# Cross-attention group loop re-pipelined across head groups, with the per-group weight load split in two

A Trainium2 kernel in raw Bass, reviewed for correctness before it was run.

## The reference

~~~python
import numpy as np
import jax
import jax.numpy as jnp
def _softmax(x, axis=-1):
    return jax.nn.softmax(x, axis=axis)
def _gelu(x):
    return jax.nn.gelu(x, approximate=True)
def _silu(x):
    return jax.nn.silu(x)
def _sigmoid(x):
    return jax.nn.sigmoid(x)
def _layernorm(x, axis=-1, eps=1e-05):
    m = jnp.mean(x, axis=axis, keepdims=True)
    v = jnp.var(x, axis=axis, keepdims=True)
    return (x - m) / jnp.sqrt(v + eps)
def _scatter_add(tgt, idx, src, axis=0):
    return tgt.at[idx].add(src)
def _segment_sum(src, seg, n):
    return jax.ops.segment_sum(src, seg, n)
kernel_name = 'mk_decoder_postln_d1_seqx_r4_0e3bf9'
def setup_inputs(seed: int=0):
    np.random.seed(seed)
    _w = jnp.asarray
    def _rec_inputs():
        import jax
        import jax.numpy as jnp
        _rk = jax.random.key(seed)
        x = 7.22e-05 + 1 * jax.random.normal(jax.random.fold_in(_rk, 1), (8, 112, 512), jnp.float32)
        _lenS = 112 - jax.random.randint(jax.random.fold_in(_rk, 7), (8,), 0, max(1, 112 // 4) + 1, jnp.int32)
        _lenS2 = 375 - jax.random.randint(jax.random.fold_in(_rk, 8), (8,), 0, max(1, 375 // 4) + 1, jnp.int32)
        _ctx_512P = jax.random.normal(jax.random.fold_in(_rk, 11), (8, 16, 128), jnp.float32)
        _ctx_512c = jax.random.dirichlet(jax.random.fold_in(_rk, 511), 0.3 * jnp.ones((16,), jnp.float32), (8, 375))
        _ctx_512t = jnp.einsum('bsk,bkd->bsd', _ctx_512c, _ctx_512P)
        _ctx_512t = _ctx_512t * jax.lax.rsqrt(jnp.mean(jnp.square(_ctx_512t)) + 1e-12) * 0.953939
        ctx_512 = -0.000514642 + 1.00011 * (_ctx_512t + 0.3 * jax.random.normal(jax.random.fold_in(_rk, 611), (8, 375, 128), jnp.float32))
        return (x, ctx_512)
    x, ctx_512 = _rec_inputs()
    def _L0_attn_setup():
        import jax, jax.numpy as jnp
        import numpy as np
        import math
        DIM = 512
        NH = 16
        Q_RANK = 384
        KV_RANK = 128
        D_NOPE = 128
        D_ROPE = 64
        D_V = 128
        EPS = 1e-06
        B, S = (2, 512)
        THETA = 10000.0
        def _rms_norm(x, w):
            return x * jax.lax.rsqrt(jnp.mean(x * x, axis=-1, keepdims=True) + EPS) * w
        def _rope_cos_sin(seq_len, d):
            inv_freq = 1.0 / THETA ** (jnp.arange(0, d, 2, dtype=jnp.float32) / d)
            t = jnp.arange(seq_len, dtype=jnp.float32)
            freqs = jnp.outer(t, inv_freq)
            return (jnp.cos(freqs), jnp.sin(freqs))
        def _apply_rope(x, cos, sin):
            x1 = x[..., 0::2]
            x2 = x[..., 1::2]
            c = cos[None, :, None, :]
            s = sin[None, :, None, :]
            o1 = x1 * c - x2 * s
            o2 = x1 * s + x2 * c
            return jnp.stack([o1, o2], axis=-1).reshape(x.shape)
        if __name__ == '__main__':
            inp = setup_inputs()
            y = jax.jit(reference)(**inp)
            print(y.shape, y.dtype)
        key = jax.random.key(seed)
        ks = jax.random.split(key, 10)
        sd = 0.02
        return {'x': jax.random.normal(ks[0], (B, S, DIM), dtype=jnp.float32), 'wq_down': jax.random.normal(ks[1], (Q_RANK, DIM), dtype=jnp.float32) * sd, 'wq_up': jax.random.normal(ks[2], (NH * D_NOPE, Q_RANK), dtype=jnp.float32) * sd, 'wq_rope': jax.random.normal(ks[3], (NH * D_ROPE, Q_RANK), dtype=jnp.float32) * sd, 'q_norm_w': jnp.ones((Q_RANK,), dtype=jnp.float32), 'wkv_down': jax.random.normal(ks[4], (KV_RANK, DIM), dtype=jnp.float32) * sd, 'kv_norm_w': jnp.ones((KV_RANK,), dtype=jnp.float32), 'wkv_up': jax.random.normal(ks[5], (NH * (D_NOPE + D_V), KV_RANK), dtype=jnp.float32) * sd, 'wk_rope': jax.random.normal(ks[6], (D_ROPE, DIM), dtype=jnp.float32) * sd, 'wo': jax.random.normal(ks[7], (DIM, NH * D_V), dtype=jnp.float32) * sd}
    _L0_attn_all = _L0_attn_setup()
    _L0_attn_in = {k: v for k, v in _L0_attn_all.items() if k in ('wq_down', 'wq_up', 'wq_rope', 'q_norm_w', 'wkv_down', 'kv_norm_w', 'wkv_up', 'wk_rope', 'wo')}
    del _L0_attn_all
    def _L0_xattn_setup():
        import jax, jax.numpy as jnp
        import numpy as np
        B, S, H, NH, L = (2, 512, 512, 16, 128)
        HD = H // NH
        key = jax.random.key(seed)
        k1, k2, k3, k4, k5 = jax.random.split(key, 5)
        scale = 0.02
        return {'q': jax.random.normal(k1, (B, S, H), dtype=jnp.float32), 'latent_kv': jax.random.normal(k2, (B, S, L), dtype=jnp.float32), 'Wq': jax.random.normal(k3, (H, H), dtype=jnp.float32) * scale, 'Wkv_expand': jax.random.normal(k4, (2 * H, L), dtype=jnp.float32) * scale, 'Wout': jax.random.normal(k5, (H, H), dtype=jnp.float32) * scale}
    _L0_xattn_all = _L0_xattn_setup()
    _L0_xattn_in = {k: v for k, v in _L0_xattn_all.items() if k in ('Wq', 'Wkv_expand', 'Wout')}
    del _L0_xattn_all
    def _L0_ffn_setup():
        import jax, jax.numpy as jnp
        import numpy as np
        D = 512
        E = 16
        TOP_K = 2
        S_EXP = 2
        H_R = D // E * 4
        H_S = D * 4
        B, S = (4, 512)
        key = jax.random.key(seed)
        ks = jax.random.split(key, 12)
        sc = 0.02
        return {'x': jax.random.normal(ks[0], (B, S, D), jnp.float32), 'gate_w': jax.random.normal(ks[1], (D, E), jnp.float32) * sc, 'gate_b': jnp.zeros((E,), jnp.float32), 'ew1': jax.random.normal(ks[2], (E, D, H_R), jnp.float32) * sc, 'eb1': jnp.zeros((E, H_R), jnp.float32), 'ew2': jax.random.normal(ks[3], (E, H_R, D), jnp.float32) * sc, 'eb2': jnp.zeros((E, D), jnp.float32), 'sw1': jax.random.normal(ks[4], (S_EXP, D, H_S), jnp.float32) * sc, 'sb1': jnp.zeros((S_EXP, H_S), jnp.float32), 'sw2': jax.random.normal(ks[5], (S_EXP, H_S, D), jnp.float32) * sc, 'sb2': jnp.zeros((S_EXP, D), jnp.float32)}
    _L0_ffn_all = _L0_ffn_setup()
    _L0_ffn_in = {k: v for k, v in _L0_ffn_all.items() if k in ('gate_w', 'gate_b', 'ew1', 'eb1', 'ew2', 'eb2', 'sw1', 'sb1', 'sw2', 'sb2')}
    del _L0_ffn_all
    return {'x': x, 'ctx_512': ctx_512, 'L0_attn_wq_down': _L0_attn_in['wq_down'], 'L0_attn_wq_up': _L0_attn_in['wq_up'], 'L0_attn_wq_rope': _L0_attn_in['wq_rope'], 'L0_attn_q_norm_w': _L0_attn_in['q_norm_w'], 'L0_attn_wkv_down': _L0_attn_in['wkv_down'], 'L0_attn_kv_norm_w': _L0_attn_in['kv_norm_w'], 'L0_attn_wkv_up': _L0_attn_in['wkv_up'], 'L0_attn_wk_rope': _L0_attn_in['wk_rope'], 'L0_attn_wo': _L0_attn_in['wo'], 'L0_xattn_Wq': _L0_xattn_in['Wq'], 'L0_xattn_Wkv_expand': _L0_xattn_in['Wkv_expand'], 'L0_xattn_Wout': _L0_xattn_in['Wout'], 'L0_ffn_gate_w': _L0_ffn_in['gate_w'], 'L0_ffn_gate_b': _L0_ffn_in['gate_b'], 'L0_ffn_ew1': _L0_ffn_in['ew1'], 'L0_ffn_eb1': _L0_ffn_in['eb1'], 'L0_ffn_ew2': _L0_ffn_in['ew2'], 'L0_ffn_eb2': _L0_ffn_in['eb2'], 'L0_ffn_sw1': _L0_ffn_in['sw1'], 'L0_ffn_sb1': _L0_ffn_in['sb1'], 'L0_ffn_sw2': _L0_ffn_in['sw2'], 'L0_ffn_sb2': _L0_ffn_in['sb2']}
def reference(x, ctx_512, L0_attn_wq_down, L0_attn_wq_up, L0_attn_wq_rope, L0_attn_q_norm_w, L0_attn_wkv_down, L0_attn_kv_norm_w, L0_attn_wkv_up, L0_attn_wk_rope, L0_attn_wo, L0_xattn_Wq, L0_xattn_Wkv_expand, L0_xattn_Wout, L0_ffn_gate_w, L0_ffn_gate_b, L0_ffn_ew1, L0_ffn_eb1, L0_ffn_ew2, L0_ffn_eb2, L0_ffn_sw1, L0_ffn_sb1, L0_ffn_sw2, L0_ffn_sb2):
    import jax
    import jax.numpy as jnp
    def _L0_attn_ref(x, wq_down, wq_up, wq_rope, q_norm_w, wkv_down, kv_norm_w, wkv_up, wk_rope, wo):
        import jax, jax.numpy as jnp
        import numpy as np
        import math
        DIM = 512
        NH = 16
        Q_RANK = 384
        KV_RANK = 128
        D_NOPE = 128
        D_ROPE = 64
        D_V = 128
        EPS = 1e-06
        B, S = (2, 512)
        THETA = 10000.0
        def _rms_norm(x, w):
            return x * jax.lax.rsqrt(jnp.mean(x * x, axis=-1, keepdims=True) + EPS) * w
        def _rope_cos_sin(seq_len, d):
            inv_freq = 1.0 / THETA ** (jnp.arange(0, d, 2, dtype=jnp.float32) / d)
            t = jnp.arange(seq_len, dtype=jnp.float32)
            freqs = jnp.outer(t, inv_freq)
            return (jnp.cos(freqs), jnp.sin(freqs))
        def _apply_rope(x, cos, sin):
            x1 = x[..., 0::2]
            x2 = x[..., 1::2]
            c = cos[None, :, None, :]
            s = sin[None, :, None, :]
            o1 = x1 * c - x2 * s
            o2 = x1 * s + x2 * c
            return jnp.stack([o1, o2], axis=-1).reshape(x.shape)
        if __name__ == '__main__':
            inp = setup_inputs()
            y = jax.jit(reference)(**inp)
            print(y.shape, y.dtype)
        bs, seq_len, _ = x.shape
        q_c = _rms_norm(x @ wq_down.T, q_norm_w)
        q_nope = (q_c @ wq_up.T).reshape(bs, seq_len, NH, D_NOPE)
        q_pe = (q_c @ wq_rope.T).reshape(bs, seq_len, NH, D_ROPE)
        kv_c = _rms_norm(x @ wkv_down.T, kv_norm_w)
        kv_up = (kv_c @ wkv_up.T).reshape(bs, seq_len, NH, D_NOPE + D_V)
        k_nope = kv_up[..., :D_NOPE]
        v = kv_up[..., D_NOPE:]
        k_rope_shared = (x @ wk_rope.T).reshape(bs, seq_len, 1, D_ROPE)
        cos, sin = _rope_cos_sin(seq_len, D_ROPE)
        q_pe = _apply_rope(q_pe, cos, sin)
        k_rope_shared = _apply_rope(k_rope_shared, cos, sin)
        k_rope = jnp.broadcast_to(k_rope_shared, (bs, seq_len, NH, D_ROPE))
        q = jnp.concatenate([q_nope, q_pe], axis=-1)
        k = jnp.concatenate([k_nope, k_rope], axis=-1)
        scale = 1.0 / math.sqrt(D_NOPE + D_ROPE)
        scores = jnp.einsum('bqhd,bkhd->bhqk', q, k) * scale
        causal = jnp.tril(jnp.ones((seq_len, seq_len), dtype=bool))
        scores = jnp.where(causal[None, None], scores, -jnp.inf)
        probs = jax.nn.softmax(scores.astype(jnp.float32), axis=-1).astype(q.dtype)
        out = jnp.einsum('bhqk,bkhd->bqhd', probs, v)
        out = out.reshape(bs, seq_len, NH * D_V)
        return out @ wo.T
    def _L0_xattn_ref(q, latent_kv, Wq, Wkv_expand, Wout):
        import jax, jax.numpy as jnp
        import numpy as np
        B, S, H, NH, L = (2, 512, 512, 16, 128)
        HD = H // NH
        b, sq, _ = q.shape
        sk = latent_kv.shape[1]
        qp = q @ Wq.T
        kv = latent_kv @ Wkv_expand.T
        k, v = jnp.split(kv, 2, axis=-1)
        qh = qp.reshape(b, sq, NH, HD).transpose(0, 2, 1, 3)
        kh = k.reshape(b, sk, NH, HD).transpose(0, 2, 1, 3)
        vh = v.reshape(b, sk, NH, HD).transpose(0, 2, 1, 3)
        inv_sqrt_d = 1.0 / jnp.sqrt(jnp.float32(HD))
        scores = jnp.einsum('bhqd,bhkd->bhqk', qh, kh) * inv_sqrt_d
        causal = jnp.tril(jnp.ones((sq, sk), dtype=bool))
        scores = jnp.where(causal, scores, jnp.finfo(scores.dtype).min)
        attn = jax.nn.softmax(scores, axis=-1)
        out = jnp.einsum('bhqk,bhkd->bhqd', attn, vh)
        out = out.transpose(0, 2, 1, 3).reshape(b, sq, H)
        return out @ Wout.T
    def _L0_ffn_ref(x, gate_w, gate_b, ew1, eb1, ew2, eb2, sw1, sb1, sw2, sb2):
        import jax, jax.numpy as jnp
        import numpy as np
        D = 512
        E = 16
        TOP_K = 2
        S_EXP = 2
        H_R = D // E * 4
        H_S = D * 4
        B, S = (4, 512)
        b, s, d = x.shape
        xf = x.reshape(-1, d)
        gates = jax.nn.softmax(xf @ gate_w + gate_b, axis=-1)
        topv, topi = jax.lax.top_k(gates, TOP_K)
        combine = jnp.sum(jax.nn.one_hot(topi, E, dtype=xf.dtype) * topv[..., None], axis=1)
        h = jax.nn.gelu(jnp.einsum('nd,edh->neh', xf, ew1) + eb1, approximate=False)
        eo = jnp.einsum('neh,ehd->ned', h, ew2) + eb2
        routed = jnp.einsum('ned,ne->nd', eo, combine)
        hs = jax.nn.gelu(jnp.einsum('nd,sdh->snh', xf, sw1) + sb1[:, None, :], approximate=False)
        shared = jnp.einsum('snh,shd->nd', hs, sw2) + jnp.sum(sb2, axis=0)
        return (shared + routed).reshape(b, s, d)
    x = _layernorm(x + _L0_attn_ref(x, L0_attn_wq_down, L0_attn_wq_up, L0_attn_wq_rope, L0_attn_q_norm_w, L0_attn_wkv_down, L0_attn_kv_norm_w, L0_attn_wkv_up, L0_attn_wk_rope, L0_attn_wo), axis=-1)
    x = _layernorm(x + _L0_xattn_ref(x, ctx_512, L0_xattn_Wq, L0_xattn_Wkv_expand, L0_xattn_Wout), axis=-1)
    x = _layernorm(x + _L0_ffn_ref(x, L0_ffn_gate_w, L0_ffn_gate_b, L0_ffn_ew1, L0_ffn_eb1, L0_ffn_ew2, L0_ffn_eb2, L0_ffn_sw1, L0_ffn_sb1, L0_ffn_sw2, L0_ffn_sb2), axis=-1)
    return x
_drawn_inputs = setup_inputs
def setup_inputs(seed=0):
    import zlib
    import numpy as np
    out = dict(_drawn_inputs(seed))
    spreads = {'L0_attn_q_norm_w': (1.0, 0.6),
     'L0_attn_kv_norm_w': (1.0, 0.6),
     'L0_ffn_gate_b': (0.0, 0.8),
     'L0_ffn_eb1': (0.0, 0.8),
     'L0_ffn_eb2': (0.0, 0.496),
     'L0_ffn_sb1': (0.0, 0.1),
     'L0_ffn_sb2': (0.0, 0.1)}
    factors = {'L0_attn_wq_down': 8.0,
     'L0_attn_wq_up': 8.0,
     'L0_attn_wq_rope': 8.0,
     'L0_attn_wk_rope': 8.0,
     'L0_xattn_Wq': 8.0,
     'L0_ffn_gate_w': 3.284,
     'L0_ffn_ew1': 6.286,
     'L0_ffn_ew2': 5.905}
    for name, (base, spread) in spreads.items():
        noise = np.random.default_rng([zlib.crc32(name.encode()), seed]).standard_normal(out[name].shape)
        drawn = base * np.exp(spread * noise) if base else spread * noise
        out[name] = jnp.asarray(drawn.astype(out[name].dtype))
    for name, factor in factors.items():
        out[name] = (out[name] * factor).astype(out[name].dtype)
    return out
~~~

## The kernel before

This version passed the check below.

Parts that the change does not touch are left out, as marked.

~~~python
from collections import namedtuple
from contextlib import ExitStack
import concourse.bass as bass
from concourse import mybir
ALU = mybir.AluOpType
ACT = mybir.ActivationFunctionType
AX = mybir.AxisListType.X
F32 = mybir.dt.float32
F32R = mybir.dt.float32r
BF16 = mybir.dt.bfloat16
P = 128
B, S, D = 8, 112, 512
CTX = 375
T = B * S
TT = T // P
HALF = T // 2
HB = B // 2
KD = D // P
NH = 16
GH = 4
NG = NH // GH
QR, LAT, DN, DR = 384, 128, 128, 64
KQ = QR // P
DXH = D // NH
E = 16
HT = 48
FG = 4
NF = HT // FG
NSH = 32 // FG
RMS_EPS, LN_EPS = 1e-6, 1e-5
ATT_SCALE = float(DN + DR) ** -0.5
X_SCALE = float(DXH) ** -0.5
A_ROPE, A_UP, A_K = 0, KQ * 256, KQ * 256 + GH * QR
A_SIZE = A_K + GH * LAT
B_V, B_O = 0, GH * LAT
B_SIZE = B_O + GH * D
A_PIECES = [(0, A_UP), (A_UP, A_UP + 1024), (A_UP + 1024, A_SIZE)]
B_PIECES = [(B_V, B_O), (B_O, B_O + 2 * D), (B_O + 2 * D, B_SIZE)]
X_Q, X_K, X_V, X_O = 0, D, D + P, D + 2 * P
X_SIZE = X_O + D
CHUNK = 2 * D
ROW = CHUNK + 2
def weave(steps, pattern, **fill):
    order = []
    for b in steps:
        for entry in pattern:
            if isinstance(entry, str):
                order += fill[entry].get(b, [])
            elif 0 <= b - entry[1] < B:
                order.append((entry[0], b - entry[1]))
    return order
def group_of(item):
    return (1, item[1:]) if item[0] == NEXT else (0, item)
NEXT, LAST = "+", "!"
LN_PARTS = [(0, TT - 2), (TT - 2, TT)]
ATT_PRE = [("E", 0), ("O", 0), ("A", 0), ("R", 0), ("E", 1), ("A", 1), ("A", 2), ("O", 1), ("Q", 0, 0),
           ("R", 1), ("Q", 1, 0), ("Q", 2, 0), ("Q", 3, 0), ("Q", 0, 1), ("G", 0), ("SB", 0), ("Q", 1, 1)]
_fill = {
    0: [("SB", 1), ("G", 1), ("Q", 2, 1), ("SB", 2), ("G", 2), ("B", 0), ("B", 1)],
    1: [("B", 2), ("Q", 3, 1)],
    2: [("G", 3), (NEXT, "SA", 0), ("G", 4)],
    3: [("G", 5), ("B", 3), (NEXT, "SA", 1), (NEXT, "SA", 2), (NEXT, "E", 0), (NEXT, "O", 0)],
    4: [("W", 0), (NEXT, "A", 0), ("G", 6), (NEXT, "R", 0)],
    5: [("W", 1), (NEXT, "E", 1), ("G", 7)],
    6: [(NEXT, "A", 1), ("W", 2), (NEXT, "A", 2), (NEXT, "O", 1)],
    7: [(NEXT, "Q", 0, 0), ("W", 3), (NEXT, "R", 1)],
    8: [(LAST, "CX"), (LAST, "L"), (NEXT, "Q", 1, 0), ("W", 4), (LAST, "LN1", 0), (NEXT, "Q", 2, 0),
        (NEXT, "Q", 3, 0), (NEXT, "Q", 0, 1)],
    9: [(LAST, "U1", 0), (LAST, "U1", 1), (LAST, "U1", 2), (NEXT, "G", 0), ("W", 5), (LAST, "U1", 3),
        (LAST, "U1", 4), (NEXT, "SB", 0), (NEXT, "Q", 1, 1), ("W", 6), (LAST, "LN1", 1)]}
ATT_PE = weave(range(10), [("Z", 2), ("S", 0), ("T", 1), "fill"], fill=_fill)
ATT_ACT = weave(range(10), [("Z", 2), ("T", 1), ("S", 0), "fill"], fill=_fill)
ATT_DVE = weave(range(10), [("S", 0), ("T", 1), ("Z", 2), ("N", 0), "fill"], fill=_fill)
ATT_POOL_PRE = [("O", 0), ("R", 0), ("O", 1), ("R", 1)]
ATT_POOL = weave(range(10), [("N", 0), "fill"],
                 fill={3: [(NEXT, "O", 0)], 4: [(NEXT, "R", 0)], 6: [(NEXT, "O", 1)], 7: [(NEXT, "R", 1)],
                       8: [(LAST, "CX"), (LAST, "L"), (LAST, "KB")]})
X_PRE = [("V", 0), ("K", 0), ("Q", 0), ("U1", 5), ("U1", 6)]
_fill = {
    0: [("X",)], 1: [("Q", 1)], 2: [("K", 1)], 3: [("V", 1), (LAST, "F", 0)],
    4: [(LAST, "F", 1), (LAST, "G", 0)], 5: [(NEXT, "L"), ("W", 0)], 6: [("W", 1)],
    7: [("W", 2), (NEXT, "K", 0)], 8: [(NEXT, "Q", 0), ("W", 3)], 9: [("W", 4), (NEXT, "V", 0), (LAST, "LN2", 0)],
    10: [(LAST, "U2", 0), (LAST, "U2", 1), (LAST, "U2", 2), ("W", 5)],
    11: [(LAST, "U2", 3), (LAST, "U2", 4), ("W", 6), (LAST, "LN2", 1)]}
X_PE = weave(range(12), [("S", 0), ("Z", 3), "fill", ("T", 1)], fill=_fill)
X_ACT = weave(range(12), [("Z", 3), "fill", ("S", 0), ("T", 1)], fill=_fill)
X_DVE = weave(range(12), [("S", 0), ("Z", 3), "fill", ("N", 0), ("T", 1)], fill=_fill)
X_POOL = weave(range(12), [("N", 0), "fill"], fill={0: [("X",)], 5: [(NEXT, "L")]})
class Jobs:
    def __init__(self, first, pre, body, kinds):
        self.pre = [i for i in pre if i[0] in kinds]
        self.body = [i for i in body if group_of(i)[1][0] in kinds]
        self.last = [i for i in self.body if i[0] != NEXT]
        own = self.pre + self.last
        self.per = {k: sum(i[0] == k for i in own) for k in kinds}
        self.rank = {i: sum(j[0] == i[0] for j in own[:n]) for n, i in enumerate(own)}
        self.first = first
        self.end = first + len(self.pre) + len(self.body) * (NG - 1) + len(self.last)
    def count(self, item, g):
        return self.per[item[0]] * g + self.rank[item] + 1
    def base(self, g):
        return self.first + len(self.pre) + len(self.body) * g
    def place(self, places, item, g, number):
        n = places.index(item)
        if n >= 2:
            dg, prev = group_of(places[n - 2])
        elif places is self.pre:
            return Place(n % 2, number + n, None, None)
        else:
            dg, prev = group_of([i for m, i in enumerate(self.body) if m % 2 == n][-1])
            dg -= 1
        return Place(n % 2, number + n, prev, self.count(prev, g + dg))
Place = namedtuple("Place", "bank number prev prev_count")
AJ = Jobs(0, ATT_PRE, ATT_PE, "AEOQGBW")
XJ = Jobs(AJ.end, X_PRE, X_PE, "QKVW")
def turns(fori, jobs, pre, body, step, between=None):
    def run(order, places, g, number):
        for i in order:
            dg, item = group_of(i[1:] if i[0] == LAST else i)
            step(item, g + dg, jobs.place(places, i, g, number) if i in places else None)
    run(pre, jobs.pre, 0, jobs.first)
    if between:
        between()
    with fori(0, NG - 1) as g:
        run([i for i in body if i[0] != LAST], jobs.body, g, jobs.base(g))
    run([i for i in body if i[0] != NEXT], jobs.last, NG - 1, jobs.base(NG - 1))
def last_batch(tile):
    return (P * tile + P - 1) // S
def build(nc, d, scratch, out):
    with ExitStack() as ctx:
        def sb(name, shape, dt=F32, at=ctx):
            return at.enter_context(nc.sbuf_tensor(name, shape, dt))
        def pair(name, shape, at=ctx):
            return sb(name + "_hi", shape, F32R, at), sb(name + "_lo", shape, F32R, at)
        def sem(name):
            return ctx.enter_context(nc.semaphore(name))
        ps = ctx.enter_context(nc.psum_tensor("ps", [P, 8, 512], F32))
# ... lines 138 to 198 left out
        x2T_hi, x2T_lo = pair("x2T", [P, KD, T])
        b1 = sb("b1", [P, FG])
        gw = sb("gw", [P, KD, E])
        gw_hi, gw_lo = pair("gw", [P, KD, E])
        gb = sb("gb", [P, E])
        rev = sb("rev", [P, E])
        lg = sb("lg", [E, T])
        ct = sb("ct", [TT * E, P])
        e2 = sb("e2", [E + 2, D])
        e2_hi, e2_lo = pair("e2", [E + 2, D])
        cT_f = sb("cT_f", [E + 2, T])
        cT_hi, cT_lo = pair("cT", [E + 2, T])
        x2_ld, wk_ld, c_ld, acc_ld, st_ld, cx_ld, b_ld, cs_st, cT_ld, out_st = map(
            sem, "x2_ld wk_ld c_ld acc_ld st_ld cx_ld b_ld cs_st cT_ld out_st".split())
        x_ld = [sem(f"x_ld{k}") for k in range(KD)]
        w_ld = [sem(f"w_ld{k}") for k in range(KD)]
        pack_ld = [sem(f"pack_ld{half}") for half in range(2)]
        f_ld = [sem(f"f_ld{i}") for i in range(2)]
        cb_ld = [sem(f"cb_ld{j}") for j in range(FG)]
        (const_done, in_hi, in_lo, down_done, sq_done, eps_done, root_done, rinv_done, nat_done,
         kvn_hi, kvn_lo, tr_done, tr_hi, tr_lo, kr_done, kr_mul, kr_rot, krh, krl) = map(sem, (
            "const_done in_hi in_lo down_done sq_done eps_done root_done rinv_done nat_done kvn_hi "
            "kvn_lo tr_done tr_hi tr_lo kr_done kr_mul kr_rot krh krl").split())
        (a_hi, a_lo, bw_hi, bw_lo, xl_hi, xl_lo, xo_hi, xo_lo) = map(
            sem, "a_hi a_lo bw_hi bw_lo xl_hi xl_lo xo_hi xo_lo".split())
        a_job_hi = {k: sem(f"att_{k}_hi") for k in "AQB"}
# ... lines 225 to 241 left out
        PASSES = 3
# ... lines 243 to 250 left out
        def _(sp):
            for k in range(KD):
                sp.dma_start(wd[:, k, 0:D], d["wdown"][:, k, 0:D]).then_inc(w_ld[k], 16)
                sp.dma_start(xT[:, k, 0:HALF], d["xT"][:, k, 0:HALF]).then_inc(x_ld[k], 16)
            sp.dma_start(xT[:, :, HALF:T], d["xT"][:, :, HALF:T]).then_inc(x2_ld, 16)
            sp.dma_start(wd[:, :, D:768], d["wdown"][:, :, D:768]).then_inc(wk_ld, 16)
            for dst, name in ((ident, "ident"), (maskf, "mask"), (wnorm, "wnorm")):
                sp.dma_start(dst[:, :], d[name]).then_inc(c_ld, 16)
            sp.dma_start(tab[:, :, :], d["tab"]).then_inc(c_ld, 16)
            sp.dma_start(stage[:, 0:A_SIZE], d["wa"][0, :, :]).then_inc(st_ld, 16)
            sp.dma_start(acc[:, :, :], d["xN"]).then_inc(acc_ld, 16)
            def pack(g, half):
                sp.wait_ge(rot_lo, 2 * g + half + 2)
                for part, src in enumerate((ro_hi, ro_lo)):
                    for o in range(2):
# ... lines 266 to 270 left out
            def load_b(g):
                sp.wait_ge(a_lo, g * len(A_PIECES) + len(A_PIECES))
                sp.dma_start(stage[:, 0:B_SIZE], d["wb"][g, :, :]).then_inc(st_ld, 16)
            load_b(0)
            pack(0, 0)
            pack(0, 1)
            with sp.Fori(1, NG) as g:
                sp.wait_ge(bw_lo, g * len(B_PIECES))
                sp.dma_start(stage[:, 0:A_SIZE], d["wa"][g, :, :]).then_inc(st_ld, 16)
                load_b(g)
                pack(g, 0)
                pack(g, 1)
            sp.wait_ge(bw_lo, NG * len(B_PIECES))
            sp.dma_start(stage[:, 0:X_SIZE], d["wx"][0, :, :]).then_inc(st_ld, 16)
            sp.wait_ge(sc_done, B * NG)
            sp.dma_start(cx[:, :, :], d["ctxT"][:, :, 0:S]).then_inc(cx_ld, 16)
            with sp.Fori(1, NG) as g:
                sp.wait_ge(xo_lo, g)
                sp.dma_start(stage[:, 0:X_SIZE], d["wx"][g, :, :]).then_inc(st_ld, 16)
            sp.wait_ge(xo_lo, NG)
            with sp.Fori(0, (4 * NF + 2) // 2) as i:
                for s in range(2):
                    sp.wait_ge(fw_lo, 2 * i + s + 1)
                    sp.dma_start(stage[:, s * ROW:(s + 1) * ROW], d["wf"][2 * i + s, :, :])\
                      .then_inc(f_ld[s], 16)
            for t in range(TT):
                sp.wait_ge(ln_out, 2 * TT + t + 1)
                sp.dma_start(out[:, t, :], acc[:, t, :]).then_inc(out_st, 16)
            sp.wait_ge(out_st, 16 * TT)
        @block.gpsimd
        def _(pool):
            def normalise(base, g, b, per):
                m = base + per * g + b
                p = Pt[0:S, b % 2, :].rearrange("p (h k) -> p h k", h=GH)
                pool.wait_ge(inv_done, m + 1)
                nc.gpsimd.tensor_tensor(p, p, rowinv[0:S, b % 2, :].unsqueeze(2).broadcast_to([S, GH, S]),
                                        ALU.mult).then_inc(norm_done, 1)
            def low_l(g):
                pool.wait_ge(xl_hi, g + 1)
                nc.gpsimd.tensor_tensor(wx_lo[:, 0:X_O], stage[:, 0:X_O], f32(wx_hi[:, 0:X_O]),
                                        ALU.subtract).then_inc(xl_lo, 1)
            pool.sem_inc(rot_lo, 1)
            for i, (lo, hi) in enumerate(A_PIECES):
                pool.wait_ge(a_hi, i + 1)
                nc.gpsimd.tensor_tensor(wa_lo[:, lo:hi], stage[:, lo:hi], f32(wa_hi[:, lo:hi]),
                                        ALU.subtract).then_inc(a_lo, 1)
            def att_step(item, g, at):
                kind, j = item[0], item[-1]
                if kind == "O":
                    for k in "EO":
                        pool.wait_ge(a_free[k], AJ.count((k, j), g))
                    nc.gpsimd.tensor_tensor(rt[:, 0, :], rt[:, 0, :], ru[:, 0, :], ALU.subtract)
                    nc.gpsimd.tensor_tensor(rt[:, 1, :], rt[:, 1, :], ru[:, 1, :], ALU.add)\
                      .then_inc(rot_add, 1)
                elif kind == "R":
                    pool.wait_ge(rot_hi, 2 * g + j + 1)
                    pool.wait_ge(pack_ld[1 - j], 16 + 256 * (g + j))
                    if not isinstance(g, int):
                        pool.wait_ge(sc_done, B * g - B + HB * (j + 1))
                    nc.gpsimd.tensor_tensor(ro_lo[:, :, :], rt[:, :, :], f32(ro_hi[:, :, :]),
                                            ALU.subtract).then_inc(rot_lo, 1)
                elif kind == "N":
                    normalise(0, g, j, B)
                elif kind == "CX":
                    pool.wait_ge(cxs_hi, 1)
                    nc.gpsimd.tensor_tensor(cx_lo[:, :, :], cx[:, :, :], f32(cx_hi[:, :, :]), ALU.subtract)\
                      .then_inc(cxs_lo, 1)
                elif kind == "KB":
                    pool.wait_ge(sc_done, B * NG)
                    for t in (kb_hi, kb_lo):
                        nc.gpsimd.memset(f32(t[:, :, :, :]), 0.0).then_inc(kb_zero, 1)
                elif kind == "L":
                    low_l(0)
            turns(pool.Fori, AJ, ATT_POOL_PRE, ATT_POOL, att_step)
            pool.wait_ge(a_free["W"], 1 + NG * TT)
            for dst, name in ((gw[:, :, :], "gw"), (gb[:, :], "gb"),
                              (rev[:, :], "rev"), (e2[:, :], "e2")):
                pool.dma_start(dst, d[name]).then_inc(b_ld, 16)
            nc.gpsimd.memset(f32(cT_hi[:, :]), 1.0).then_inc(e_one, 1)
            nc.gpsimd.memset(f32(cT_lo[:, :]), 0.0).then_inc(e_one, 1)
            def x_step(item, g, at):
                if item[0] == "N":
                    normalise(NG * B, g, item[1], B)
                elif item[0] == "X":
                    pool.wait_ge(xo_hi, g + 1)
                    nc.gpsimd.tensor_tensor(wx_lo[:, X_O:X_SIZE], stage[:, X_O:X_SIZE],
                                            f32(wx_hi[:, X_O:X_SIZE]), ALU.subtract).then_inc(xo_lo, 1)
                elif item[0] == "L":
                    low_l(g)
            turns(pool.Fori, XJ, [], X_POOL, x_step)
            pool.wait_ge(g_ct, 1)
            pool.dma_start(scratch.rearrange("e (t p) -> t e p", p=P), ct[:, :]).then_inc(cs_st, 16)
            pool.wait_ge(cs_st, 16)
            pool.dma_start(cT_f[0:E, :], scratch).then_inc(cT_ld, 16)
            with pool.Fori(0, E // FG) as q:
                for j in range(FG):
                    pool.wait_ge(cb_free, FG * q + j + 1)
                    pool.dma_start(cb[:, j, :], scratch[FG * q + j, :].partition_broadcast(P))\
                        .then_inc(cb_ld[j], 16)
        @block.scalar
        def _(act):
            def copy(dst, src, **kw):
# ... lines 373 to 375 left out
            for k in range(KD):
# ... lines 377 to 379 left out
                copy(xT_hi[:, k, 0:HALF], xT[:, k, 0:HALF]).then_inc(in_hi, 1)
            act.wait_ge(x2_ld, 16)
            copy(xT_hi[:, :, HALF:T], xT[:, :, HALF:T]).then_inc(in_hi, 1)
            act.wait_ge(wk_ld, 16)
            copy(wd_hi[:, :, D:768], wd[:, :, D:768]).then_inc(in_hi, 1)
            act.wait_ge(c_ld, 64)
            copy(identb[0:S, :], ident[0:S, 0:S])
            copy(maskb[0:S, :], maskf[0:S, :]).then_inc(const_done, 1)
            for r in range(2):
# ... lines 389 to 398 left out
                if r == 1:
                    act.wait_ge(in_lo, 2 * KD + 2)
                    act.wait_ge(st_ld, 16)
                    for lo, hi in A_PIECES:
                        copy(wa_hi[:, lo:hi], stage[:, lo:hi]).then_inc(a_hi, 1)
                for b in range(HB * r, HB * r + HB):
                    act.wait_ge(nat_done, b + 1)
# ... lines 406 to 420 left out
            def split_l(g):
                act.wait_ge(st_ld, 32 * NG + 16 * g + 16)
                copy(wx_hi[:, 0:X_O], stage[:, 0:X_O]).then_inc(xl_hi, 1)
            def probabilities(m, b):
                act.wait_ge(max_done, m + 1)
# ... lines 426 to 434 left out
            def att_step(item, g, at):
                kind, j = item[0], item[-1] if len(item) < 3 else item[1]
                if kind in ("A", "Q", "B"):
                    act.wait_ge(job_done, at.number + 1)
                    bank = ps[:, 6 + at.bank, :]
                    if kind == "A":
# ... lines 441 to 446 left out
                elif kind == "G":
                    act.wait_ge(job_done, at.number + 1)
                    copy(sT[0:S, j % 2, :], ps[0:S, 6 + at.bank, 0:GH * S]).then_inc(a_free["G"], 1)
                elif kind == "R":
# ... lines 451 to 453 left out
                elif kind == "SA":
                    lo, hi = A_PIECES[j]
                    act.wait_ge(st_ld, 32 * g + 16)
                    copy(wa_hi[:, lo:hi], stage[:, lo:hi]).then_inc(a_hi, 1)
                elif kind == "SB":
                    if j == 0:
                        act.wait_ge(st_ld, 32 * g + 32)
                        act.wait_ge(a_free["A"], AJ.count(("A", KQ - 1), g))
                    elif j == 1:
                        act.wait_ge(job_done, AJ.base(g))
                    copy(part_b(j, wa_hi, ws_hi), stage[:, slice(*B_PIECES[j])]).then_inc(bw_hi, 1)
                elif kind == "S":
                    probabilities(B * g + j, j)
# ... lines 467 to 473 left out
                elif kind == "CX":
                    act.wait_ge(cx_ld, 16)
                    copy(cx_hi[:, :, :], cx[:, :, :]).then_inc(cxs_hi, 1)
                elif kind == "L":
                    split_l(0)
                elif kind == "LN1":
                    layernorm_root(0, j)
                elif kind == "U1":
                    turned(0, j, x1T_hi)
            turns(act.Fori, AJ, ATT_PRE, ATT_ACT, att_step)
            def x_step(item, g, at):
                kind, j = item[0], item[-1]
                m = NG * B + B * g
                if kind == "L":
                    split_l(g)
                elif kind == "X":
                    act.wait_ge(job_done, XJ.base(g))
                    copy(wx_hi[:, X_O:X_SIZE], stage[:, X_O:X_SIZE]).then_inc(xo_hi, 1)
                elif kind in ("Q", "K", "V"):
                    act.wait_ge(job_done, at.number + 1)
                    bank = ps[:, 6 + at.bank, :]
                    if kind == "Q":
                        ins = copy(qx_hi[:, j * HALF:(j + 1) * HALF], bank[:, 0:HALF], scale=X_SCALE)
                    elif kind == "V":
                        ins = copy(vN_hi[0:S, HB * j:HB * j + HB, :],
                                   bank[0:S, :].rearrange("p (b v) -> p b v", b=HB))
                    else:
                        act.wait_ge(kb_zero, 2)
                        for h in range(GH):
# ... lines 503 to 518 left out
                elif kind == "LN2":
                    layernorm_root(1, j)
                elif kind == "U2":
                    turned(1, j, x2T_hi)
                elif kind == "F":
                    act.wait_ge(f_ld[j], 16)
                    copy(ws_hi[:, j * CHUNK:(j + 1) * CHUNK], stage[:, j * ROW:j * ROW + CHUNK])\
                        .then_inc(fw_hi, 1)
                elif kind == "G":
                    act.wait_ge(b_ld, 64)
                    copy(gw_hi[:, :, :], gw[:, :, :]).then_inc(g_hi, 1)
                    copy(e2_hi[:, :], e2[:, :]).then_inc(e_hi, 1)
            turns(act.Fori, XJ, X_PRE, X_ACT, x_step)
            for t in range(*LN_PARTS[1]):
                turned(1, t, x2T_hi)
            def up_tile(n, par, j, routed):
                for half in range(2):
                    q = 2 * FG * n + 2 * j + half
                    slot = (2 * j + half) % 4
                    cols = slice(half * HALF, (half + 1) * HALF)
                    act.wait_ge(up_done, q + 1)
                    act.wait_ge(h_lo_done, q + 1)
                    bias = b1[:, j:j + 1]
                    src = ps[:, slot, 0:HALF]
                    if routed is None:
# ... lines 544 to 551 left out
            def stage_of(n, par, routed):
                for j in range(FG):
# ... lines 554 to 558 left out
                    else:
                        dst = ws_hi[:, (j - 1) * D:(j + 1) * D]
                    copy(dst, stage[:, s * ROW:s * ROW + CHUNK]).then_inc(fw_hi, 1)
            stage_of(0, 0, None)
            act.wait_ge(g_step, 3)
            nc.scalar.activation(gt[1][:, :, :], gt[1][:, :, :], ACT.Exp).then_inc(g_exp, 1)
            stage_of(1, 1, None)
            with act.Fori(0, (NSH - 2) // 2) as i:
                stage_of(2 * i + 2, 0, None)
                stage_of(2 * i + 3, 1, None)
            act.wait_ge(cT_ld, 16)
            act.wait_ge(e_one, 2)
            copy(cT_hi[0:E, :], cT_f[0:E, :]).then_inc(e_hi, 1)
# ... lines 572 to 578 left out
        def _(dve):
# ... lines 580 to 594 left out
            low(wd_lo[:, :, D:768], wd[:, :, D:768], wd_hi[:, :, D:768]).then_inc(in_lo, 1)
            dve.wait_ge(c_ld, 64)
            for r in range(2):
                rows = slice(HB * r, HB * r + HB)
# ... lines 599 to 675 left out
            def turned(i, t, dst, hi):
                dve.wait_ge(lt_hi, TT * i + t + 1)
                cols = slice(t * P, (t + 1) * P)
                low(dst[:, :, cols], ps[:, t % 4, :].rearrange("p (c s) -> p c s", c=KD), hi[:, :, cols])\
                    .then_inc(lt_lo, 1)
            def att_step(item, g, at):
                kind, j = item[0], item[-1] if len(item) < 3 else item[1]
                m = B * g + j if kind in ("S", "N", "T", "Z") else None
                if kind in ("A", "Q", "B"):
                    dve.wait_ge(a_job_hi[kind], AJ.count(item, g))
                    bank = ps[:, 6 + at.bank, :]
                    if kind == "A":
# ... lines 688 to 696 left out
                elif kind in "EO":
                    dst = rt if kind == "E" else ru
                    tabs = (0, 1) if kind == "E" else (1, 0)
                    dve.wait_ge(job_done, at.number + 1)
                    if kind == "E":
                        dve.wait_ge(rot_lo, 2 * g + j + 1)
# ... lines 703 to 707 left out
                elif kind == "SA":
                    lo, hi = A_PIECES[j]
                    dve.wait_ge(a_hi, len(A_PIECES) * g + j + 1)
                    low(wa_lo[:, lo:hi], stage[:, lo:hi], wa_hi[:, lo:hi]).then_inc(a_lo, 1)
                elif kind == "SB":
                    dve.wait_ge(bw_hi, len(B_PIECES) * g + j + 1)
# ... lines 714 to 734 left out
            turns(dve.Fori, AJ, ATT_PRE, ATT_DVE, att_step)
            def x_step(item, g, at):
                kind, j = item[0], item[-1]
                m = NG * B + B * g
                if kind in ("Q", "K", "V"):
                    dve.wait_ge(x_job_hi[kind], XJ.count(item, g))
                    bank = ps[:, 6 + at.bank, :]
                    bs = slice(HB * j, HB * j + HB)
# ... lines 743 to 748 left out
                    else:
                        for h in range(GH):
                            r = slice(DXH * h, DXH * (h + 1))
                            ins = low(kb_lo[r, bs, h, :],
                                      bank[r, 0:HALF].rearrange("p (b s) -> p b s", b=HB),
                                      kb_hi[r, bs, h, :])
                    ins.then_inc(x_free[kind], 1)
                elif kind == "S":
                    row_max(m + j, j)
# ... lines 758 to 776 left out
                elif kind == "U2":
                    turned(1, j, x2T_lo, x2T_hi)
                elif kind == "F":
                    dve.wait_ge(fw_hi, j + 1)
                    cols = slice(j * CHUNK, (j + 1) * CHUNK)
                    nc.vector.tensor_copy(b1[:, 2 * j:2 * j + 2], stage[:, j * ROW + CHUNK:(j + 1) * ROW])
                    low(ws_lo[:, cols], stage[:, j * ROW:j * ROW + CHUNK], ws_hi[:, cols]).then_inc(fw_lo, 1)
                elif kind == "G":
                    dve.wait_ge(g_hi, 1)
                    low(gw_lo[:, :, :], gw[:, :, :], gw_hi[:, :, :]).then_inc(g_lo, 1)
                    dve.wait_ge(e_hi, 1)
                    low(e2_lo[:, :], e2[:, :], e2_hi[:, :]).then_inc(e_lo, 1)
            turns(dve.Fori, XJ, X_PRE, X_DVE, x_step)
            for t in range(*LN_PARTS[1]):
                turned(1, t, x2T_lo, x2T_hi)
            step = [0]
            def then(ins):
                step[0] += 1
                ins.then_inc(g_step, 1)
                dve.wait_ge(g_step, step[0])
            def wide(ap):
                return ap.unsqueeze(2).broadcast_to([P, TT, E])
            def per_expert(ap):
                return ap[:, :].unsqueeze(1).broadcast_to([P, TT, E])
            def gates():
                V = nc.vector
# ... lines 803 to 842 left out
            def down_tile(n, t):
                dve.wait_ge(y_done, TT * n + t + 1)
                nc.vector.tensor_tensor(acc[:, t, :], ps[:, 4 + t % 4, :], acc[:, t, :], ALU.add)\
                  .then_inc(y_free, 1)
            def stage_of(n, par, routed, down=True):
                tiles = [(0, 1), (2, 3), (4, 5), (6,)]
                for j in range(FG):
# ... lines 850 to 865 left out
                    else:
                        dst, hi = (x[:, (j - 1) * D:(j + 1) * D] for x in (ws_lo, ws_hi))
                        nc.vector.tensor_copy(b1[:, j - 1:j + 1], stage[:, s * ROW + CHUNK:(s + 1) * ROW])
                    low(dst, stage[:, s * ROW:s * ROW + CHUNK], hi).then_inc(fw_lo, 1)
            stage_of(0, 0, None, down=False)
            gates()
# ... lines 872 to 895 left out
        def _(pe):
            mm = nc.tensor.matmul
            def product(dst, terms, start=True, stop=True):
                ops = [p for w, x in terms for p in three(w, x)]
                for i, (w, x) in enumerate(ops):
# ... lines 901 to 970 left out
            def att_step(item, g, at):
# ... lines 972 to 989 left out
                elif kind == "Q":
                    pe.wait_ge(a_free["A"], AJ.count(("A", KQ - 1), g))
                    cols = slice(item[2] * HALF, (item[2] + 1) * HALF)
                    ins = product(bank[:, 0:HALF],
# ... lines 994 to 1001 left out
                elif kind == "W":
                    pe.wait_ge(z_free, 2 + B * g + last_batch(j) + 1)
                    pe.wait_ge(a_free["B"], AJ.count(("B", GH - 1), g))
                    ins = product(bank, [(two((ZT_hi, ZT_lo), slice(None), h, slice(j * P, (j + 1) * P)),
                                          two(ws, slice(None), slice(h * D, (h + 1) * D)))
                                         for h in range(GH)])
                elif kind == "G":
                    if isinstance(g, int) and g == 0 and j == 0:
                        keys_ready()
                    pe.wait_ge(a_free["Q"], AJ.count(("Q", GH - 1, j // HB), g))
                    pe.wait_ge(pack_ld[j // HB], 16 + 256 * (g + 1))
                    tok = slice(j * S, (j + 1) * S)
# ... lines 1014 to 1020 left out
                if at:
                    ins.then_inc(job_done, 1)
                if kind == "S":
                    pe.wait_ge(exp_done, B * g + j + 1)
                    pe.wait_ge(a_free["G"], AJ.count(("G", j), g))
                    for h in range(GH):
                        ins = nc.tensor.transpose(ps[0:S, j % 2, h * S:(h + 1) * S],
# ... lines 1028 to 1035 left out
            def att_ready():
                for item in AJ.pre[-2:]:
                    pe.wait_ge(a_free[item[0]], AJ.count(item, 0))
            turns(pe.Fori, AJ, ATT_PRE, ATT_PE, att_step, att_ready)
            pe.wait_ge(a_free["W"], 1 + NG * TT)
            def x_step(item, g, at):
# ... lines 1042 to 1046 left out
                if kind in ("Q", "K", "V"):
                    pe.wait_ge(xl_lo, g + 1)
                    pe.wait_ge(cxs_lo, 1)
                    cols = slice(j * HALF, (j + 1) * HALF)
                    ctx_half = tuple(x[:, HB * j:HB * j + HB, :].rearrange("p b s -> p (b s)")
                                     for x in (cx_hi, cx_lo))
                if kind == "Q":
                    pe.wait_ge(lt_lo, (4, TT)[j])
                    ins = product(bank[:, 0:HALF],
                                  [(two(wx, slice(None), slice(X_Q + P * k, X_Q + P * k + P)),
# ... lines 1057 to 1060 left out
                    for b in range(HB):
                        ins = product(bank[0:S, b * P:(b + 1) * P],
                                      [(two((cx_hi, cx_lo), slice(None), HB * j + b, slice(None)),
                                        two(wx, slice(None), slice(X_V, X_V + P)))])
                elif kind == "W":
                    pe.wait_ge(z_free, 2 + m + last_batch(j) + 1)
                    pe.wait_ge(xo_lo, g + 1)
                    ins = product(bank, [(two((zx_hi, zx_lo), slice(None), slice(j * P, (j + 1) * P)),
                                          two(wx, slice(None), slice(X_O, X_O + D)))])
                if at:
                    ins.then_inc(job_done, 1)
                if kind == "S":
                    pe.wait_ge(exp_done, m + j + 1)
                    pe.wait_ge(x_free["K"], XJ.count(("K", j // HB), g))
                    pe.wait_ge(x_free["Q"], XJ.count(("Q", j // HB), g))
                    mask(ps[0:S, j % 2, 0:GH * S], identb, maskb)
                    keys = tuple(x[:, j, :, :].rearrange("p h s -> p (h s)") for x in (kb_hi, kb_lo))
                    ops = three(two((qx_hi, qx_lo), slice(None), slice(j * S, (j + 1) * S)), keys)
                    for i, (w, x) in enumerate(ops):
                        ins = mm(ps[0:S, j % 2, 0:GH * S], w, x, start=False, stop=i == 2,
                                 skip_group_check=True)
                    ins.then_inc(sc_done, 1)
                elif kind == "T":
                    transposes(m + j, j)
                elif kind == "Z":
                    pe.wait_ge(x_free["V"], XJ.count(("V", j // HB), g))
                    weigh(m + j, j, two((vN_hi, vN_lo), slice(0, S), j, slice(None)))
                elif kind == "U1":
                    turn(0, j)
                elif kind == "U2":
                    turn(1, j)
            turns(pe.Fori, XJ, X_PRE, X_PE, x_step,
                  lambda: (pe.wait_ge(x_free["Q"], 1), pe.wait_ge(lt_lo, TT)))
            def logits(half):
                pe.wait_ge(g_lo, 1)
                if half == 0:
                    pe.wait_ge(z_free, 2 + 2 * NG * B)
                for k in range(KD):
                    w = two((gw_hi, gw_lo), slice(None), k, slice(None))
                    x = two((x2T_hi, x2T_lo), slice(None), k, slice(half * HALF, (half + 1) * HALF))
                    ops = [(a, b_) for a in w for b_ in x]
                    for i, (a, b_) in enumerate(ops):
                        ins = mm(ps[0:E, 4 + half, 0:HALF], a, b_, start=k == 0 and i == 0,
                                 stop=k == KD - 1 and i == len(ops) - 1)
                ins.then_inc(g_log, 1)
            def logits_turned():
                pe.wait_ge(g_lg, 2)
                pe.wait_ge(x_free["W"], 1 + NG * TT)
                for t in range(TT):
                    ins = nc.tensor.transpose(ps[:, 7, t * E:(t + 1) * E], lg[:, t * P:(t + 1) * P],
                                              ident[0:E, 0:E])
                ins.then_inc(g_done, 1)
            def up_tile(n, j):
# ... lines 1114 to 1116 left out
                for half in range(2):
                    q = 2 * FG * n + 2 * j + half
                    pe.wait_ge(gelu_done, q + 1)
                    if first and j == 0:
                        pe.wait_ge(lt_lo, TT + (5, TT)[half])
                    product(ps[:, (2 * j + half) % 4, 0:HALF],
                            [(two(ws, slice(None), slice(D * j + P * k, D * j + P * k + P)),
# ... lines 1124 to 1130 left out
                if first and j == 2:
                    logits_turned()
            def down_tile(n, par, t, biases=False):
                if t == 0:
                    pe.wait_ge(h_lo_done, 4 + 2 * FG * n + 2 * FG)
# ... lines 1136 to 1142 left out
                product(dst, [(two((h_hi, h_lo), slice(None), par, j, tok),
                               two((w2_hi, w2_lo), slice(None), par, j, slice(None))) for j in range(FG)],
                        start=not biases).then_inc(y_done, 1)
            def stage_of(n, par, down=True):
                tiles = [(0, 1), (2, 3), (4, 5), (6,)]
                for j in range(FG):
# ... lines 1149 to 1169 left out
def layouts(inputs):
# ... lines 1171 to 1215 left out
    c, s = np.tile(np.cos(ang).T, (4, 1)), np.tile(np.sin(ang).T, (4, 1))
# ... lines 1217 to 1222 left out
def kernel(**inputs):
# ... lines 1224 to 1227 left out
    d = {k: nc.dram_tensor(f"in_{k}", v.shape, F32, kind="ExternalInput").ap() for k, v in arrays.items()}
    scratch = nc.dram_tensor("mix_scratch", (E, T), F32, kind="Internal").ap()
    out = nc.dram_tensor("out", (T, D), F32, kind="ExternalOutput").ap()
# ... lines 1231 to 1234 left out
~~~

## The change

The cross-attention loop used to drain its score, softmax and value pipeline at the end of each head group. The change moves steps 0 to 3 of group 0 into a prologue and lets each loop trip run steps 4 to 11 of group g together with steps 0 to 3 of group g+1. `weave` gets a `wrap` mode that emits those overlapped items as `NEXT`. The Q/K/V weights and the output weights are staged by separate DMAs on `st_ld` and `xo_ld`.

~~~diff
--- before.py
+++ after.py
@@ -39,20 +39,22 @@
 X_Q, X_K, X_V, X_O = 0, D, D + P, D + 2 * P
 X_SIZE = X_O + D
 CHUNK = 2 * D
 ROW = CHUNK + 2
-def weave(steps, pattern, **fill):
+NEXT, LAST = "+", "!"
+def weave(steps, pattern, wrap=False, **fill):
     order = []
     for b in steps:
         for entry in pattern:
             if isinstance(entry, str):
                 order += fill[entry].get(b, [])
             elif 0 <= b - entry[1] < B:
                 order.append((entry[0], b - entry[1]))
+            elif wrap and b - entry[1] >= B:
+                order.append((NEXT, entry[0], b - entry[1] - B))
     return order
 def group_of(item):
     return (1, item[1:]) if item[0] == NEXT else (0, item)
-NEXT, LAST = "+", "!"
 LN_PARTS = [(0, TT - 2), (TT - 2, TT)]
 ATT_PRE = [("E", 0), ("O", 0), ("A", 0), ("R", 0), ("E", 1), ("A", 1), ("A", 2), ("O", 1), ("Q", 0, 0),
            ("R", 1), ("Q", 1, 0), ("Q", 2, 0), ("Q", 3, 0), ("Q", 0, 1), ("G", 0), ("SB", 0), ("Q", 1, 1)]
 _fill = {
@@ -74,19 +76,26 @@
 ATT_POOL_PRE = [("O", 0), ("R", 0), ("O", 1), ("R", 1)]
 ATT_POOL = weave(range(10), [("N", 0), "fill"],
                  fill={3: [(NEXT, "O", 0)], 4: [(NEXT, "R", 0)], 6: [(NEXT, "O", 1)], 7: [(NEXT, "R", 1)],
                        8: [(LAST, "CX"), (LAST, "L"), (LAST, "KB")]})
-X_PRE = [("V", 0), ("K", 0), ("Q", 0), ("U1", 5), ("U1", 6)]
+X_START = [("V", 0), ("K", 0), ("Q", 0), ("U1", 5), ("U1", 6)]
+_first = {1: [("Q", 1)], 2: [("K", 1)], 3: [("V", 1)]}
 _fill = {
-    0: [("X",)], 1: [("Q", 1)], 2: [("K", 1)], 3: [("V", 1), (LAST, "F", 0)],
-    4: [(LAST, "F", 1), (LAST, "G", 0)], 5: [(NEXT, "L"), ("W", 0)], 6: [("W", 1)],
-    7: [("W", 2), (NEXT, "K", 0)], 8: [(NEXT, "Q", 0), ("W", 3)], 9: [("W", 4), (NEXT, "V", 0), (LAST, "LN2", 0)],
-    10: [(LAST, "U2", 0), (LAST, "U2", 1), (LAST, "U2", 2), ("W", 5)],
-    11: [(LAST, "U2", 3), (LAST, "U2", 4), ("W", 6), (LAST, "LN2", 1)]}
-X_PE = weave(range(12), [("S", 0), ("Z", 3), "fill", ("T", 1)], fill=_fill)
-X_ACT = weave(range(12), [("Z", 3), "fill", ("S", 0), ("T", 1)], fill=_fill)
-X_DVE = weave(range(12), [("S", 0), ("Z", 3), "fill", ("N", 0), ("T", 1)], fill=_fill)
-X_POOL = weave(range(12), [("N", 0), "fill"], fill={0: [("X",)], 5: [(NEXT, "L")]})
+    4: [("X",), (NEXT, "L")],
+    5: [("W", 0), (NEXT, "K", 0)],
+    6: [("W", 1), (NEXT, "Q", 0)],
+    7: [("W", 2), (LAST, "F", 0), (NEXT, "V", 0)],
+    8: [("W", 3), (LAST, "F", 1)],
+    9: [("W", 4), (LAST, "G", 0), (LAST, "LN2", 0), (NEXT, "Q", 1)],
+    10: [(LAST, "U2", 0), (LAST, "U2", 1), (LAST, "U2", 2), ("W", 5), (NEXT, "K", 1)],
+    11: [(LAST, "U2", 3), (LAST, "U2", 4), (NEXT, "V", 1), ("W", 6), (LAST, "LN2", 1)]}
+_pe = [("S", 0), ("Z", 3), "fill", ("T", 1)]
+_act = [("Z", 3), "fill", ("S", 0), ("T", 1)]
+_dve = [("S", 0), ("Z", 3), "fill", ("N", 0), ("T", 1)]
+X_PRE_PE, X_PRE_ACT, X_PRE_DVE = (X_START + weave(range(4), p, fill=_first) for p in (_pe, _act, _dve))
+X_PE, X_ACT, X_DVE = (weave(range(4, 12), p, wrap=True, fill=_fill) for p in (_pe, _act, _dve))
+X_PRE_POOL = weave(range(4), [("N", 0)])
+X_POOL = weave(range(4, 12), [("N", 0), "fill"], wrap=True, fill={4: [("X",), (NEXT, "L")]})
 class Jobs:
     def __init__(self, first, pre, body, kinds):
         self.pre = [i for i in pre if i[0] in kinds]
         self.body = [i for i in body if group_of(i)[1][0] in kinds]
@@ -111,9 +120,9 @@
             dg -= 1
         return Place(n % 2, number + n, prev, self.count(prev, g + dg))
 Place = namedtuple("Place", "bank number prev prev_count")
 AJ = Jobs(0, ATT_PRE, ATT_PE, "AEOQGBW")
-XJ = Jobs(AJ.end, X_PRE, X_PE, "QKVW")
+XJ = Jobs(AJ.end, X_PRE_PE, X_PE, "QKVW")
 def turns(fori, jobs, pre, body, step, between=None):
     def run(order, places, g, number):
         for i in order:
             dg, item = group_of(i[1:] if i[0] == LAST else i)
@@ -207,10 +216,10 @@
         e2 = sb("e2", [E + 2, D])
         e2_hi, e2_lo = pair("e2", [E + 2, D])
         cT_f = sb("cT_f", [E + 2, T])
         cT_hi, cT_lo = pair("cT", [E + 2, T])
-        x2_ld, wk_ld, c_ld, acc_ld, st_ld, cx_ld, b_ld, cs_st, cT_ld, out_st = map(
-            sem, "x2_ld wk_ld c_ld acc_ld st_ld cx_ld b_ld cs_st cT_ld out_st".split())
+        xo_ld, x2_ld, wk_ld, c_ld, acc_ld, st_ld, cx_ld, b_ld, cs_st, cT_ld, out_st = map(
+            sem, "xo_ld x2_ld wk_ld c_ld acc_ld st_ld cx_ld b_ld cs_st cT_ld out_st".split())
         x_ld = [sem(f"x_ld{k}") for k in range(KD)]
         w_ld = [sem(f"w_ld{k}") for k in range(KD)]
         pack_ld = [sem(f"pack_ld{half}") for half in range(2)]
         f_ld = [sem(f"f_ld{i}") for i in range(2)]
@@ -280,14 +289,17 @@
                 load_b(g)
                 pack(g, 0)
                 pack(g, 1)
             sp.wait_ge(bw_lo, NG * len(B_PIECES))
-            sp.dma_start(stage[:, 0:X_SIZE], d["wx"][0, :, :]).then_inc(st_ld, 16)
+            sp.dma_start(stage[:, 0:X_O], d["wx"][0, :, 0:X_O]).then_inc(st_ld, 16)
+            sp.dma_start(stage[:, X_O:X_SIZE], d["wx"][0, :, X_O:X_SIZE]).then_inc(xo_ld, 16)
             sp.wait_ge(sc_done, B * NG)
             sp.dma_start(cx[:, :, :], d["ctxT"][:, :, 0:S]).then_inc(cx_ld, 16)
             with sp.Fori(1, NG) as g:
+                sp.wait_ge(xl_lo, g)
+                sp.dma_start(stage[:, 0:X_O], d["wx"][g, :, 0:X_O]).then_inc(st_ld, 16)
                 sp.wait_ge(xo_lo, g)
-                sp.dma_start(stage[:, 0:X_SIZE], d["wx"][g, :, :]).then_inc(st_ld, 16)
+                sp.dma_start(stage[:, X_O:X_SIZE], d["wx"][g, :, X_O:X_SIZE]).then_inc(xo_ld, 16)
             sp.wait_ge(xo_lo, NG)
             with sp.Fori(0, (4 * NF + 2) // 2) as i:
                 for s in range(2):
                     sp.wait_ge(fw_lo, 2 * i + s + 1)
@@ -356,9 +368,9 @@
                     nc.gpsimd.tensor_tensor(wx_lo[:, X_O:X_SIZE], stage[:, X_O:X_SIZE],
                                             f32(wx_hi[:, X_O:X_SIZE]), ALU.subtract).then_inc(xo_lo, 1)
                 elif item[0] == "L":
                     low_l(g)
-            turns(pool.Fori, XJ, [], X_POOL, x_step)
+            turns(pool.Fori, XJ, X_PRE_POOL, X_POOL, x_step)
             pool.wait_ge(g_ct, 1)
             pool.dma_start(scratch.rearrange("e (t p) -> t e p", p=P), ct[:, :]).then_inc(cs_st, 16)
             pool.wait_ge(cs_st, 16)
             pool.dma_start(cT_f[0:E, :], scratch).then_inc(cT_ld, 16)
@@ -486,9 +498,10 @@
                 m = NG * B + B * g
                 if kind == "L":
                     split_l(g)
                 elif kind == "X":
-                    act.wait_ge(job_done, XJ.base(g))
+                    act.wait_ge(xo_ld, 16 * g + 16)
+                    act.wait_ge(x_free["W"], 1 + TT * g)
                     copy(wx_hi[:, X_O:X_SIZE], stage[:, X_O:X_SIZE]).then_inc(xo_hi, 1)
                 elif kind in ("Q", "K", "V"):
                     act.wait_ge(job_done, at.number + 1)
                     bank = ps[:, 6 + at.bank, :]
@@ -527,9 +540,9 @@
                 elif kind == "G":
                     act.wait_ge(b_ld, 64)
                     copy(gw_hi[:, :, :], gw[:, :, :]).then_inc(g_hi, 1)
                     copy(e2_hi[:, :], e2[:, :]).then_inc(e_hi, 1)
-            turns(act.Fori, XJ, X_PRE, X_ACT, x_step)
+            turns(act.Fori, XJ, X_PRE_ACT, X_ACT, x_step)
             for t in range(*LN_PARTS[1]):
                 turned(1, t, x2T_hi)
             def up_tile(n, par, j, routed):
                 for half in range(2):
@@ -785,9 +798,9 @@
                     dve.wait_ge(g_hi, 1)
                     low(gw_lo[:, :, :], gw[:, :, :], gw_hi[:, :, :]).then_inc(g_lo, 1)
                     dve.wait_ge(e_hi, 1)
                     low(e2_lo[:, :], e2[:, :], e2_hi[:, :]).then_inc(e_lo, 1)
-            turns(dve.Fori, XJ, X_PRE, X_DVE, x_step)
+            turns(dve.Fori, XJ, X_PRE_DVE, X_DVE, x_step)
             for t in range(*LN_PARTS[1]):
                 turned(1, t, x2T_lo, x2T_hi)
             step = [0]
             def then(ins):
@@ -1069,8 +1082,10 @@
                                           two(wx, slice(None), slice(X_O, X_O + D)))])
                 if at:
                     ins.then_inc(job_done, 1)
                 if kind == "S":
+                    if isinstance(g, int) and j == 0:
+                        pe.wait_ge(lt_lo, TT)
                     pe.wait_ge(exp_done, m + j + 1)
                     pe.wait_ge(x_free["K"], XJ.count(("K", j // HB), g))
                     pe.wait_ge(x_free["Q"], XJ.count(("Q", j // HB), g))
                     mask(ps[0:S, j % 2, 0:GH * S], identb, maskb)
@@ -1088,10 +1103,12 @@
                 elif kind == "U1":
                     turn(0, j)
                 elif kind == "U2":
                     turn(1, j)
-            turns(pe.Fori, XJ, X_PRE, X_PE, x_step,
-                  lambda: (pe.wait_ge(x_free["Q"], 1), pe.wait_ge(lt_lo, TT)))
+            def x_ready():
+                for item in XJ.pre[-2:]:
+                    pe.wait_ge(x_free[item[0]], XJ.count(item, 0))
+            turns(pe.Fori, XJ, X_PRE_PE, X_PE, x_step, x_ready)
             def logits(half):
                 pe.wait_ge(g_lo, 1)
                 if half == 0:
                     pe.wait_ge(z_free, 2 + 2 * NG * B)
~~~

## The check

The check is the build for the chip, then a run in the instruction-level simulator with its race detector on. The run must end, and the outputs must be finite and agree with the reference within bounds. The ways it can end:

A. it passes
B. a data race: two accesses to the same memory (SBUF, PSUM or DRAM) that nothing orders, a PSUM bank conflict among them
C. a semaphore race: a wait that different increments can meet, or an increment or clear that is not ordered with a wait and can change what the wait sees
D. deadlock or hang: instructions wait on each other for ever, whether the build finds the cycle, the simulator stops, or the run times out
E. NaN or inf turns up in an output or on the way
F. wrong values: finite, but they differ from the reference by more than the check allows
G. a read of memory that was never written or still holds another tile's data, or an access out of bounds
H. the build refuses the kernel: no space, an operand or instruction that the hardware rules do not allow, or a check of the builder such as low-precision accumulation
I. the chip stops the program with an error

## The review, before the run

**Item coverage.** The prologue weave gives S0–S3, Z0, T0–T2 and N0–N3. The body gives S4–S7, Z1–Z7, T3–T7, then `NEXT` S0–S3, Z0 and T0–T2. The last run drops the `NEXT` items, so each group still gets eight of each. The index `m = NG * B + B * g` receives g+1 for `NEXT` items, and B = 8 is even, so parities and cumulative waits continue.

**Job banks 6 and 7.** `XJ.pre` is V0 K0 Q0 Q1 K1 V1, six entries. The body is W0 K0' Q0' W1-style interleaving of 13 entries: W0 K0' W1 Q0' W2 V0' W3 W4 Q1' W5 K1' V1' W6.
- Entry n=0 (W0, bank 0) follows W6 of the previous trip (n=12, bank 0).
- Entry n=1 (K0', bank 1) waits for V1 of group g, because dg is 1−1=0, giving count 2g+2.
- On the first trip the W6 count is 0 and does not cover K1 in bank 0. `x_ready` does, by waiting for both K1 and V1.

**wx[:, 0:X_O].** L(g+1) at step 4 overwrites weights read by the Q/K/V jobs of group g. The last of these is V1, in the prologue or in step 11 of the preceding trip. ACT has waited on `job_done` for it before reaching L. Pool follows through `xl_hi`, and PE waits on `xl_lo`.

**wx[:, X_O:].** `act.wait_ge(x_free["W"], 1 + TT * g)` means every W of group g−1 is consumed. The offset of 1 agrees with the existing `1 + NG * TT`. W6 of g−1 needs nothing from ACT's step 4, so there is no cycle.

**stage.** SP reloads 0:X_O after `xl_lo >= g` and X_O: after `xo_lo >= g`. Both cover ACT's and Pool's reads. `st_ld` still reaches 32·NG+16g+16, and `xo_ld` reaches 16g+16. The FFN load after `xo_lo >= NG` also follows L(NG−1), because ACT evacuates K0 of that group, which needed `xl_lo`, before X(NG−1).

**SP order.** L(g+1) at trip g needs SP's first DMA of trip g+1. That needs X(g−1) and L(g), both issued in trip g−1. Pool puts N4 before X; N4 needs ACT's S4, and ACT's X and L need no Pool work from the same trip. No deadlock.

**kb, qx, vN.** K0' at step 5 and Q0' at step 6 overwrite batches 0–3. ACT has already done S4, so S0–S3 are finished on PE. V0' at step 7 follows ACT's Z4, so Z0–Z3 are finished. Q1', K1' and V1' at steps 9, 10 and 11 follow S7, S7 and Z7.

**zx, least trusted.** Z0' at step 11 now precedes W6 of the old group. It writes tokens 0–111, read only by W0 at step 5. PE runs W0 before Z0', and ACT's evacuation must follow Z0'. W6 reads tokens 768–895. A group-wide W wait inside the omitted Z code would deadlock here, but the old PE order needed none.

**Z readiness for W.** `last_batch` gives 1,2,3,4,5,6,7 for W0–W6. The matching Z is one step earlier each time.

**PSUM banks 0–3.** The `lt_lo >= TT` wait moved into S0 of the prologue, still before any write over the U1 tiles. In the last run U2 starts at step 10, after T7, as before.

**Tail work.** F and G moved later, with their waits kept. F0 needs `f_ld`, which needs X(NG−1) at step 4. LN2 still follows W4 and W6.

**Build and numerics.** One extra semaphore is added, no SBUF. Register expressions have forms already in use. Arithmetic is unchanged, and no new read precedes its write.

A 90%, B 3%, C 1%, D 3%, E 0.5%, F 1%, G 0.5%, H 0.7%, I 0.3%.

Forecast: A

## The result

The version passed the check.

## Which parts matter

Each of these was run through the same check:

- the change without its part at lines 288 to 360 (from `sp.wait_ge(xo_lo, g)`) of the kernel before: deadlocked ("DeadlockException: Deadlock detected! / simulate(): machine quiescent with 19 timeline(s) still parked — deadlock: /   core 0 I-2264: parked on SemWait { wait: SyncWait { sync_type: semaphore, id: 178, ant_name: Some("pt_hi"), wait_mode: sem_ge_imm, wait_value: Some(33), wait_reg: None }, receive_overhead_ns: 7 }")

## Why

The version passed, so the question is what each risky place rests on. One run with a part left out exists. The other slips below are marked "not run".

**Pool's prologue.** The part left out reaches from the reload in SP's loop to `turns(pool.Fori, XJ, X_PRE_POOL, X_POOL, x_step)`. Without it Pool has an empty prologue, but its body begins at step 4.
- Pool's first cross-attention item is then N4 of group 0. It waits for `inv_done` at `m + 1` = 32 + 4 + 1 = 37.
- On DVE the order is N0 (step 0), T0 (step 1), then N4 (step 4). DVE must pass T0 before it reaches N4.
- Batch 0's probabilities were never normalised by Pool, so the T0 work cannot proceed. Pool waits at N4 for work that stands behind T0.

The run deadlocked with a wait for `pt_hi` at 33. As `NG * B` is 32, 33 fits the first cross-attention batch if `pt_hi` counts one per batch. The code that raises `pt_hi`, and the wait in `transposes`, are left out. Leaving the part out also restored the single `wx` reload on `st_ld`, after which nothing would raise `xo_ld` past 16, but that concerns group 1, which code order reaches later. So the run supports the Pool prologue and does not test the SP split.

**Two loads of `stage`.** SP's reloads follow `sp.wait_ge(xl_lo, g)` and `sp.wait_ge(xo_lo, g)`, raised by Pool's subtractions, the last readers of each piece.
- `st_ld` reaches 32·NG + 16g + 16 for L(g). `xo_ld` reaches 16g + 16 for X(g).
- The two loads can be in flight together, and each has its own semaphore. The Trainium skill's "DMA: Bandwidth & Descriptors" says that when two DMAs in flight share a semaphore, a wait can pass before the first has landed. One shared semaphore would risk that (not run).
- L(g+1) in trip g needs X(g−1) and L(g), both in trip g−1 or before the loop. There is no cycle.

**Weights in `wx`.** L(g+1) at step 4 follows V1 of group g, which ACT evacuated in the prologue or in step 11 of the previous trip. X(g) holds `act.wait_ge(x_free["W"], 1 + TT * g)`, so every W of group g−1 has been read. The old `job_done` wait alone would have said nothing about the new `xo_ld` load (not run).

**Data reused early.**
- K0' (step 5) and Q0' (step 6) follow ACT's S4, after S0–S3 on PE.
- V0' (step 7) follows ACT's Z4.
- Q1', K1' and V1' (steps 9, 10, 11) follow S7, S7 and Z7.

Moving V0' before Z3 would let it overwrite values that Z3 still needs (not run).

**PSUM.** The prologue jobs leave K1 in job bank 0 (`ps` bank 6) and V1 in job bank 1 (`ps` bank 7). The first body job W0 takes job bank 0, but its predecessor count, for W6 of "group −1", is 7·0 = 0 and protects nothing. `x_ready` waits for both K1 and V1. Its old form, a wait for one Q, would not itself cover K1, but S4, which PE runs at step 4 before W0, waits for `x_free["K"]` at the count of K1, so K1 is covered there too (not run).

The `lt_lo` wait moved ahead of S0, because S0 and S1 write banks 0 and 1, and DVE's `turned` reads the U1 tiles from `ps[:, t % 4, :]`. Leaving it after the prologue would take that wait away from S1, which reuses bank 1 of tile 5 (not run).

**Overlapping groups in `zx`.** Z0' writes tokens 0–111 at step 11, while W6 reads 768–895.

**Not settled.** The bodies of `probabilities`, `transposes`, `weigh` and several Z and N branches are left out.

## On a chip

The result reports no time, so whether the overlap saves any on a chip is open; nothing shown answers it. The ordering of the two loads rests on waiting for each DMA's full increment of 16, which agrees with the DMA page.

## The review in hindsight

The forecast was right. What carried it was checking each early overwrite against an engine's own order ("ACT has already done S4, so S0–S3 are finished on PE") together with the bank count that showed W6's count is 0 on the first trip and that `x_ready` fills the gap, although the wait in S4 for K1 fills it as well.

One real gap remains. The coverage paragraph lists N0–N3 for the prologue but never says that Pool must run them too, or what follows if it does not. The run with a part left out points at exactly that: `[]` became `X_PRE_POOL`, and a Pool that starts at N4 waits for `inv_done` 37 while DVE stands at T0. The review spent its least-trusted slot on `zx` instead.

A smaller slip is that "W0 K0' Q0' W1-style interleaving" contradicts the correct list that follows it.

## What to carry to other kernels

When a loop is re-pipelined so that some steps move into a prologue, check that every engine taking part in those steps has its own prologue. The run above deadlocked when the part holding Pool's was left out. Give loads that can be in flight together separate semaphores, as the DMA page advises, and recount each against its waits. Recompute first-trip predecessor waits by hand, since a count of zero protects nothing by itself, and look for the other waits that stand before the reuse.
